# A change to a kernel

A Trainium2 kernel in raw Bass. Each change is traced through the code before it is run; then its result is given, and at the end why.

## The inputs

The reference program's inputs, by name, type and shape:

~~~text
x: float32 [6250, 128]
src: int32 [206250]
dst: int32 [206250]
edge_attr_48: float32 [206250, 48]
L0_gnn_w_self: float32 [128, 128]
L0_gnn_w_neigh: float32 [128, 128]
L0_gnn_b_neigh: float32 [128]
L1_gnn_Wl: float32 [128, 128]
L1_gnn_bl: float32 [128]
L1_gnn_Wr: float32 [128, 128]
L1_gnn_gn_weight: float32 [128]
L1_gnn_gn_bias: float32 [128]
L1_gnn_mean_scale: float32 [128]
L2_gnn_W: float32 [3, 128, 128]
L2_gnn_att_src: float32 [3, 4, 32]
L2_gnn_att_dst: float32 [3, 4, 32]
L2_gnn_bias: float32 [3, 128]
L3_gnn_u: float32 [64, 16]
L3_gnn_W1: float32 [288, 256]
L3_gnn_b1: float32 [256]
L3_gnn_W2: float32 [256, 128]
L3_gnn_b2: float32 [128]
~~~

## The kernel

This version passes the check below. Parts that the changes do not touch are left out, as marked.

~~~python
from collections import namedtuple
from contextlib import ExitStack
import concourse.bass as bass
from concourse import mybir
P = 128
D = 128
HEADS = 4
HC = D // HEADS
HW = HC + 1
AW = HEADS * HW
ROW = AW + HEADS
LAYERS = 3
# ... lines 13 to 16 left out
GROUP = 32
# ... lines 18 to 26 left out
STATS_LAYERS = 2
# ... lines 28 to 36 left out
FAR = -1.0e30
# ... lines 38 to 56 left out
def build_graph_network(nc, g, a, out):
# ... lines 58 to 77 left out
    with ExitStack() as ctx:
# ... lines 79 to 85 left out
        bank = ctx.enter_context(nc.psum_tensor("bank", [P, 8, 512], F32))
# ... lines 87 to 89 left out
        arena = sb("arena", [P, ARENA])
        taken = [0]
        def carve(size):
            taken[0] += size
            return arena[:, taken[0] - size:taken[0]]
        x_mem = sb("x_mem", [P, max(NT * D, P * KB + 2 * CELL_GROUP)])
        X = x_mem[:, 0:NT * D].rearrange("p (t d) -> p t d", d=D)
        H = carve(NT * ROW).rearrange("p (t w) -> p t w", w=ROW)
        acc = sb("acc", [P, NT * ROW])
        dst_local = sb("dst_local", [P, NR + 2 * GROUP])
        src_of = sb("src_of", [P, NR + 2 * GROUP])
        last_edge = sb("last_edge", [P, NR + 2 * GROUP], BF16)
        offsets = sb("offsets", [64, NR + 2 * GROUP], I32)
        dst_score = sb("dst_score", [P, NT * HEADS])
        dst_parts = sb("dst_parts", [P, NT * PARTS * HEADS], BF16)
        gathered = carve(2 * GROUP * ROW).rearrange("p (k w) -> p k w", w=ROW)
        pick = carve(GROUP * P).rearrange("p (k e) -> p k e", e=P)
        staged_idx = sb("staged_idx", [P, 2 * GROUP], I32)
        pick_dist = sb("pick_dist", [P, ROUND, P], BF16)
        node_stat = sb("node_stat", [P, 6, NT])
        degree, inv_degree, has_edge, no_edge_far, real_node, rows_before = (
            node_stat[:, k, :] for k in range(6))
        last_row = sb("last_row", [P, NT], I32)
        ident = sb("ident", [P, P])
        col256 = sb("col256", [P, 2 * P])
        col_index = col256[:, 0:P]
        KEYS = max(2 * P, CELLS * PAIR)
        key_line = sb("key_line", [P, KEYS], BF16)
        ident_bf = sb("ident_bf", [P, P], BF16)
        rel_node = sb("rel_node", [P, CG + 2])
        acc_at = sb("acc_at", [1, CG + 4], I32)
        tri = sb("tri", [P, P])
        ones = sb("ones", [P, P])
        part_index = sb("part_index", [P, 1])
        w_self = sb("w_self", [D, D])
        w_neigh = sb("w_neigh", [D, D])
        w_l = sb("w_l", [D, D])
        w_r = sb("w_r", [D, D])
        w_att = sb("w_att", [D, LAYERS, D + 2 * HEADS])
        att_vec = sb("att_vec", [D, LAYERS, 2 * HEADS])
        w1 = sb("w1", [P, 4, HID])
        w2 = sb("w2", [P, 2, D])
        bias_row = sb("bias_row", [1, D])
        node_bias = sb("node_bias", [P, 2, D])
        att_bias = sb("att_bias", [P, LAYERS, D])
        norm_par = sb("norm_par", [P, 3, D])
        u0 = sb("u0", [UD, 1])
        b1 = sb("b1", [P, 2])
        WEIGHTS = 2 * LAYERS * HEADS + 18 + LAYERS
        GW = TG * D
        scratch_mem = carve(SCRATCH)
        def over(start, parts, *shape):
            size = 1
            for n in shape:
                size *= n
            v = scratch_mem[0:parts, start:start + size]
            return v.rearrange("p (a b) -> p a b", a=shape[0]) if len(shape) == 2 else v
        xc, sq, xn, tr_a, tr_b = (over(n * GW, P, TG, D) for n in range(5))
        tr_c = over(5 * GW, EA, TG, P)
        cat = over(6 * GW, P, TG, 3 * EA)
        ln_stats = sb("ln_stats", [P, TG, 6])
        ln_mean_var = sb("ln_mean_var", [P, TG, 2])
        ln_root = sb("ln_root", [P, 2, TG])
        ln_coef = sb("ln_coef", [P, 2, TG])
        rest = sb("rest", [P, TG, HEADS])
        minus_one = sb("minus_one", [P, 1])
        minus_part = sb("minus_part", [P, 1])
        ea_in = x_mem[0:2 * EA, 0:2 * SCAN].rearrange("p (b e) -> p b e", b=2)
        ea_max = x_mem[0:2 * EA, 2 * SCAN:3 * SCAN]
        ea_sum = x_mem[0:2 * EA, 3 * SCAN:4 * SCAN]
        ea_flag = x_mem[0:2 * EA, 4 * SCAN:6 * SCAN].bitcast(BF16).rearrange("p (b m e) -> p b m e", b=2, m=2)
        ea_out = x_mem[:, 6 * SCAN:6 * SCAN + 4 * SCAN_CHUNKS * 2 * EA].rearrange(
            "p (b s c w) -> p b s c w", b=2, s=2, c=SCAN_CHUNKS)
        half_of = sb("half_of", [2, 2 * EA], BF16)
        bound = sb("bound", [P, 2], I32)
        bound_f = sb("bound_f", [P, 4])
        on_bound = sb("on_bound", [P, 2, NT])
        carry_diag = sb("carry_diag", [EA, 2 * EA])
        carry_row = sb("carry_row", [P, 2 * EA])
        start_flag = over(0, GROUP, 2, HEADS * P)
# ... lines 170 to 176 stand in the diff
        carry_f = sb("carry_f", [HEADS, GROUP + 1])
        carry_b = sb("carry_b", [HEADS, GROUP + 1])
        cross = sb("cross", [HEADS, 2, GROUP])
        pick_t = scratch_mem[:, 3968:3968 + GROUP * P // 2].bitcast(BF16).rearrange("p (k e) -> p k e", k=GROUP)
        log_scale = sb("log_scale", [1, HEADS])
        old_scale = sb("old_scale", [P, HEADS])
        acc_f = acc[:, :]
        big = gathered[:, :, :].rearrange("p a b -> p (a b)")
        at = 2 * NB * P
        sd_row = big[:, at:at + NB * SD_W].bitcast(I32).rearrange("p (k c) -> p k c", k=NB)
        dst_row = big[:, at + NB * SD_W:at + NB * (SD_W + P + 1)].rearrange("p (k c) -> p k c", k=NB)
        def part(n):
            return big[:, n * NB * P:(n + 1) * NB * P]
        src_now, edge_now, edge_before = (part(n).bitcast(I32).rearrange("p (k c) -> p k c", k=NB) for n in (2, 3, 4))
        edge_cmp = part(1).bitcast(I32).rearrange("p (k c) -> p k c", k=NB)
        sel = part(0)[:, 0:4 * P].rearrange("p (r q) -> p r q", r=4)
        pick_f = pick[:, :, :].rearrange("p a b -> p (a b)")
        cells = pick_f[:, 0:2 * NB * P].rearrange("p (k c) -> p k c", k=NB)
        src_row, is_last = (pick_f[:, n * NB * P:(n + 1) * NB * P].rearrange("p (k c) -> p k c", k=NB) for n in (0, 1))
        flag_a, flag_b = (scratch_mem[:, 5 * GW + n * NB * P // 2:5 * GW + (n + 1) * NB * P // 2].bitcast(BF16)
                          .rearrange("p (k c) -> p k c", k=NB) for n in range(2))
        change = scratch_mem[:, 0:NB * (P + 1)].rearrange("p (k c) -> p k c", k=NB)
        half = NB * (P + 1) + P
        dst_bf = scratch_mem[:, half:half + NB * P // 2].bitcast(BF16).rearrange("p (k c) -> p k c", k=NB)
        dst_tail = scratch_mem[0:GROUP, half + NB * P // 2:half + (NB + 1) * P // 2].bitcast(BF16)
        tile_cols = over(half + (NB + 1) * P // 2, P, NB, 33)
        w_turned = over(4 * GW, P, LAYERS, P)
        cell_now = [acc_f[:, n * NB * P:(n + 1) * NB * P].bitcast(I32).rearrange("p (k c) -> p k c", k=NB)
                    for n in range(2)]
        hot_lo = acc_f[:, 0:2 * NB * P].rearrange("p (k c) -> p k c", c=P)
        hot_hi = acc_f[:, 2 * NB * P:2 * NB * P + NB * (KB + NB)].rearrange("p (k c) -> p k c", k=NB)
        CELL_HOMES, first = [], 0
        for home in (acc, dst_local, src_of):
            n = min(KB - first, (NT * ROW if home is acc else NR) // (2 * P))
            if n:
                CELL_HOMES.append((first, n, home[:, 0:2 * P * n].rearrange("p (k c) -> p k c", k=n)))
            first += n
        assert first == KB
        def cell_row(k):
            for first, n, rows in CELL_HOMES:
                if first <= k < first + n:
                    return rows[:, k - first, :]
        key_lo = x_mem[:, 0:P * KB].bitcast(BF16)
        now = x_mem[:, P * KB:P * KB + 2 * CELL_GROUP].bitcast(BF16).rearrange("p (b x s) -> p b x s", b=2, x=2)
        taken[0] = 0
        Hp = carve(NT * PW // 2 + NT * PW % 2).bitcast(BF16)[:, 0:NT * PW].rearrange("p (t w) -> p t w", w=PW)
        cell_mem = [carve(BW // 2).bitcast(BF16) for _ in range(BUFS)]
        hot_src = carve(RING * P // 2).bitcast(BF16).rearrange("p (r e t) -> p r e t", e=P, t=PAIR)
        hot_cell = carve(RING * CELLS // 2).bitcast(BF16).rearrange("p (r e t) -> p r e t", e=CELLS, t=PAIR)
        place = carve(2 * P)
        folded = carve(D + 2)
        assert taken[0] <= ARENA
        masks_row = scratch_mem[0:1, 0:3 * (NR + GROUP)].rearrange("p (m n) -> p m n", m=3)
        line_a, line_b, line_c, line_d = (acc[0:1, n * NR:(n + 1) * NR] for n in range(4))
        end_cols = sb("end_cols", [P, 2, NB])
        att_w = big[:, NT * D:NT * (D + 6 * HEADS)].rearrange("p (m t h) -> p m t h", m=6, h=HEADS)
        X_LAST = big[:, 0:NT * D].rearrange("p (t d) -> p t d", d=D)
        x_last_flat = big[:, 0:NT * D]
        EARLY = GROUP * ROW // D
        x_flat = x_mem[:, 0:NT * D]
        h_flat = H[:, :, :].rearrange("p t w -> p (t w)")
        xn_flat = xn[:, :, :].rearrange("p t d -> p (t d)")
        node_stats_in = x_mem[:, 0:NT * 2 * EA].rearrange("p (t w) -> p t w", w=2 * EA)
        bound_part = x_mem[:, NT * 2 * EA:NT * 2 * EA + TG * EA].rearrange("p (t w) -> p t w", w=EA)
        hid = pick_f[:, 0:2 * TG * P].rearrange("p (m n) -> p m n", m=2)
        cross_rows = sb("cross_rows", [GROUP, 2 * HEADS])
        iota_nodes = sb("iota_nodes", [P, NT], I32)
        SLOTS = KB + NB
        pro = sb("pro", [P, 7, SLOTS])
        slot_no, hist, total, upto, chunk_of, step_of, tmp = (pro[:, n, :] for n in range(7))
        merge = sb("merge", [P, 3, 2, NB])
        merge_at, merge_hi, merge_lo = (merge[:, n, :, :] for n in range(3))
        win = over(4 * GW + LAYERS * P, P, 4, PER_BLOCK * KB).rearrange("p n (r k) -> p n r k", r=PER_BLOCK)
        chunk_idx = sb("chunk_idx", [P, SLOTS], I32)
        int_tmp = sb("int_tmp", [P, 2, NB], I32)
        win_i = over(4 * GW + LAYERS * P + 4 * PER_BLOCK * KB, P, PER_BLOCK * KB).bitcast(I32)
        sub_at = sb("sub_at", [P, 5])
        iota_i = over(GW, P, KEYS).bitcast(I32)
        quad = over(GW + 4 * P, P, P + 1)
        quad_i = over(GW + 6 * P - 16, P, P + 1).bitcast(I32)
        line_i = over(2 * GW + P, P, KEYS).bitcast(I32)
# ... lines 258 to 290 left out
        att = sems("att", "staged picked rows_loaded turned dst_scored summed added flags0 flags1 "
                          "scored score_rows firsts ends crossed cross_rows maxima max_back shifted prob "
# ... lines 293 to 309 left out
        SCANS_PER_GROUP = SCANS // (STATS_LAYERS * NG)
        assert SCANS_PER_GROUP * STATS_LAYERS * NG == SCANS and SCANS_PER_GROUP == 2
# ... lines 312 to 329 left out
        def _(sp):
# ... lines 331 to 425 left out
            def load_flags(slot, b):
                for view, col in ((start_flag, 0), (end_flag, 1)):
# ... lines 428 to 437 left out
            for n in range(LAYERS):
# ... lines 439 to 441 left out
                if n < STATS_LAYERS:
# ... lines 443 to 446 left out
                for it in range(PAIRS - 1):
                    for b in range(2):
# ... lines 449 to 453 left out
                        if n < STATS_LAYERS:
                            for q in range(2):
                                scan_loads(n, it * 2 + b + 1, q)
                if n < STATS_LAYERS:
# ... lines 458 to 475 left out
        def _(pool):
# ... lines 477 to 538 left out
            for n in range(LAYERS):
# ... lines 540 to 553 left out
                if n < LAYERS - 1:
# ... lines 555 to 557 left out
                    if n == STATS_LAYERS - 1:
# ... lines 559 to 573 left out
        def _(act):
# ... lines 575 to 691 left out
            for n in range(LAYERS):
# ... lines 693 to 710 left out
                def act_group(it, b, head, ahead):
# ... lines 712 to 714 left out
                    for q in range(RNG):
                        if n < STATS_LAYERS and q == 2:
                            scan_copy(n, g, 0, 0)
                            scan_copy(n, g, 0, 1)
                        if n < STATS_LAYERS and q == 3:
# ... lines 720 to 722 left out
                        if n < STATS_LAYERS and q == 3:
# ... lines 724 to 777 left out
        def _(pe):
# ... lines 779 to 956 left out
            for n in range(LAYERS):
# ... lines 958 to 980 left out
                if n == STATS_LAYERS:
# ... lines 982 to 990 left out
                def turn_ends(head):
                    pe.wait_ge(att.firsts, head + 1)
                    pe.sem_inc(pe_tick, 1)
                    pe.transpose(bank[0:HEADS, 2, ENDS_AT:ENDS_AT + GROUP], seg_f[:, P - 1::P],
                                 ident[0:GROUP, 0:GROUP])
                    pe.transpose(bank[0:HEADS, 2, ENDS_AT + GROUP:ENDS_AT + 2 * GROUP], seg_m[:, 0::P],
                                 ident[0:GROUP, 0:GROUP]).then_inc(att.ends, 1)
                def turn_crossings(head):
# ... lines 999 to 1001 left out
                    pe.transpose(bank[0:GROUP, 2, CROSS_AT + HEADS:CROSS_AT + 2 * HEADS], cross[:, 1, :],
                                 ident[0:HEADS, 0:HEADS]).then_inc(att.cross_rows, 1)
                def turn_maxima(head):
                    pe.wait_ge(att.maxima, head + 1)
                    pe.sem_inc(pe_tick, 1)
                    for h in range(HEADS):
                        mm = pe.transpose(bank[:, 3, BACK_AT + h * GROUP:BACK_AT + (h + 1) * GROUP],
                                          seg_m[:, h * P:(h + 1) * P], ident[0:GROUP, 0:GROUP])
# ... lines 1010 to 1029 left out
                def pe_group(it, b, head, ahead):
# ... lines 1031 to 1034 left out
                    for m in range(NBATCH):
# ... lines 1036 to 1044 left out
                        if n < STATS_LAYERS and m >= 4:
# ... lines 1046 to 1106 left out
        def _(dve):
# ... lines 1108 to 1269 left out
            dve.memset(change[:, :, 0:1], FAR)
            dve.memset(change[:, :, P:P + 1], FAR)
            dve.tensor_scalar(change[:, :, 1:P], is_last[:, :, 0:P - 1], FAR, None, ALU.mult).then_inc(pre.changes, 1)
# ... lines 1273 to 1412 left out
            dve.tensor_scalar(no_edge_far, has_edge, 1.0, -FAR, ALU.subtract, ALU.mult)
# ... lines 1414 to 1435 left out
            dve.memset(masks_row, FAR)
# ... lines 1437 to 1448 left out
            dve.tensor_scalar(masks_row[:, 0, 0:NR], line_a[:, 0:NR], 1.0, -FAR, ALU.subtract, ALU.mult)
            dve.tensor_scalar(masks_row[:, 1, 0:NR], line_c, 1.0, -FAR, ALU.subtract, ALU.mult)
            dve.tensor_scalar(masks_row[:, 2, 0:NR - 1], line_d[:, 0:NR - 1], 1.0, -FAR, ALU.subtract, ALU.mult
# ... lines 1452 to 1476 left out
                dve.wait_ge(n2.gelu, i + 1 + FREE)
                dve.sem_inc(dve_tick, 1)
                return dve.tensor_tensor(xc[:, :, :], xc[:, :, :], acc_t[:, bass.ds(i * TG, TG), 0:D], ALU.add)
            def sum_f_before_last(i):
                if not (isinstance(i, int) and i == NTG - 1):
                    sum_f(i)
                    then()
            dve.memset(xc[:, :, :], 0.0)
            over_groups(dve, ((keep_both, 1), (sum_f_before_last, 0)))
            dve.wait_ge(n2.gelu, NTG + FREE)
            mask_padding()
            then()
            sum_f(NTG - 1).then_inc(n2.gathered_sums, 1)
            dve.wait_ge(n2.colsum, 1)
            dve.scalar_tensor_tensor(out=tr_b[:, 2, :], in0=bank[:, 6, 0:D], scalar=1.0 / g.nodes,
                                     in1=norm_par[:, 2, :], op0=ALU.mult, op1=ALU.mult)
            then()
            def centre(i):
                out_group = acc_t[:, bass.ds(i * TG, TG), 0:D]
                return dve.tensor_tensor(out_group, out_group, tr_b[:, 2, :].unsqueeze(1).to_broadcast([P, TG, D]),
                                         ALU.subtract)
            def sum_squares(i):
                dve.wait_ge(n2.squares, i + 1)
                return dve.tensor_tensor(xn[:, :, :], xn[:, :, :], tr_a[:, :, :], ALU.add)
            dve.wait_ge(n2.joined, NTG)
            dve.memset(xn[:, :, :], 0.0)
            if NTG > 1:
                centre(0).then_inc(n2.centred, 1)
            if NTG > 2:
                with dve.Fori(0, NTG - 2) as i:
                    centre(i + 1).then_inc(n2.centred, 1)
                    sum_squares(i).then_inc(n2.summed, 1)
                    then()
            centre(NTG - 1)
            then()
            mask_padding().then_inc(n2.centred, 1)
            for i in range(max(NTG - 2, 0), NTG):
                then()
                sums = sum_squares(i)
                sums.then_inc(n2.summed if i < NTG - 1 else n2.gathered_sums, 1)
            dve.wait_ge(n2.colsum, 2)
            dve.tensor_scalar(tr_b[:, 1, :], bank[:, 7, 0:D], 1.0 / g.nodes, EPS, ALU.mult, ALU.add
                              ).then_inc(n2.colvar, 1)
            dve.wait_ge(n2.colroot, 1)
            dve.reciprocal(tr_b[:, 1, :], tr_b[:, 3, :])
            then()
            dve.tensor_tensor(tr_b[:, 0, :], tr_b[:, 1, :], norm_par[:, 0, :], ALU.mult).then_inc(n2.norm_ready, 1)
            then()
            def table_parts(k, i):
                scores = bank[:, 4, 0:TG * 2 * HEADS].rearrange("p (t h) -> p t h", t=TG)
                dst_scores = scores[:, :, HEADS:2 * HEADS]
                dve.wait_ge(tab.product, k * NTG + i + 1)
                dve.sem_inc(dve_tick, 1)
                dve.tensor_copy(score_t[:, bass.ds(i * TG, TG), :], dst_scores)
                dve.tensor_copy(H[:, bass.ds(i * TG, TG), AW:ROW], scores[:, :, 0:HEADS])
                dve.tensor_copy(H[:, bass.ds(i * TG, TG), 0:AW].rearrange(
                    "p t (h c) -> p t h c", h=HEADS)[:, :, :, HC],
                    ones[:, 0:TG * HEADS].rearrange("p (t h) -> p t h", t=TG))
                dve.tensor_copy(rest[:, :, :], dst_scores)
                dve.tensor_copy(parts_t[:, bass.ds(i * TG, TG), 0, :], dst_scores).then_inc(tab.parts, 1)
                for part_no in range(1, PARTS):
                    then()
                    dve.tensor_tensor(rest[:, :, :], rest[:, :, :],
                                      parts_t[:, bass.ds(i * TG, TG), part_no - 1, :], ALU.subtract)
                    then()
                    done = dve.tensor_copy(parts_t[:, bass.ds(i * TG, TG), part_no, :], rest[:, :, :])
                then()
            def normed(i):
                dve.wait_ge(n2.x_done, i + 1)
                dve.sem_inc(dve_tick, 1)
                norm_var(i)
            over_groups(dve, ((normed, 2), (lambda i: norm_coef(i, 2 * NTG), 2), (lambda i: table_parts(0, i), 0)))
            dve.wait_ge(tab.rows, NTG + FREE)
            dve.memset(acc[:, :], 0.0)
            dve.memset(cross[:, :, :], 0.0)
            dve.memset(log_scale[:, :], 0.0)
            dve.wait_ge(st.x_kept, 16)
            dve.memset(ea_max[:, SCAN - 1:SCAN], EDGE_START)
            dve.memset(ea_sum[:, SCAN - 1:SCAN], 0.0).then_inc(st.scanned, FREE)
            then()
# ... lines 1557 to 1562 stand in the diff
                dve.memset(carry_f[:, :], FAR)
                dve.memset(carry_b[:, :], FAR)
                def group_rows(b):
                    return gathered[:, b * GROUP:(b + 1) * GROUP, :]
                def score_edges(head, b, use):
                    dve.wait_ge(att.dst_scored, head + 1)
                    dve.sem_inc(dve_tick, 1)
                    dve.tensor_reduce(raw[:, :, :], edp, AX.X, ALU.add)
                    then()
                    dve.wait_ge(att_gathered[n][b], 16 * GROUP + use * (16 * GROUP))
                    dve.sem_inc(dve_tick, 1)
                    dve.tensor_tensor(raw[:, :, :], raw[:, :, :],
                                      group_rows(b)[:, :, AW:ROW].rearrange("p s h -> p h s"), ALU.add)
                    then()
                    dve.scalar_tensor_tensor(out=score[:, :, :], in0=raw[:, :, :], scalar=SLOPE,
                                             in1=raw[:, :, :], op0=ALU.mult, op1=ALU.max
                                             ).then_inc(att.scored, 1)
# ... lines 1580 to 1588 stand in the diff
                    dve.tensor_tensor_scan(carry_f[:, 1:GROUP + 1], masks[:, b, 1, 0:GROUP],
                                           bank[0:HEADS, 2, ENDS_AT:ENDS_AT + GROUP], carry_f[:, 0:1],
                                           ALU.add, ALU.max)
                    dve.tensor_tensor_scan(carry_b[:, 0:GROUP][:, ::-1], masks[:, b, 2, 0:GROUP][:, ::-1],
                                           bank[0:HEADS, 2, ENDS_AT + GROUP:ENDS_AT + 2 * GROUP][:, ::-1], FAR,
                                           ALU.add, ALU.max)
                    then()
                    dve.tensor_tensor(cross[:, 0, :], carry_f[:, 0:GROUP], masks[:, b, 0, 0:GROUP], ALU.add)
                    dve.tensor_tensor(cross[:, 1, :], carry_b[:, 1:GROUP + 1], masks[:, b, 0, 1:GROUP + 1],
                                      ALU.add).then_inc(att.crossed, 1)
                def last_scans(head, b):
                    dve.wait_ge(att.cross_rows, head + 1)
# ... lines 1601 to 1616 stand in the diff
                    dve.tensor_tensor(score[:, :, :], score[:, :, :], back, ALU.subtract
                                      ).then_inc(att.shifted, 1)
                    dve.tensor_tensor(log_scale[:, :], cross_rows[0:1, 0:HEADS],
                                      bank[0:1, 3, BACK_AT:BACK_AT + P:GROUP], ALU.subtract
                                      ).then_inc(att.log_scale, 1)
                    dve.tensor_tensor(group_rows(b)[:, :, AW:ROW].rearrange("p s h -> p h s"), back,
                                      last_edge[:, bass.ds(slot, GROUP)].unsqueeze(1)
                                      .to_broadcast([P, HEADS, GROUP]), ALU.mult).then_inc(att.used, 1)
                def rescale(G, slot):
                    _, at = nc.values_load_multi_w_load_instructions(
                        offsets[0:1, bass.ds(slot, 1)], engines=[DVE_E], min_val=0, max_val=(NT - 1) * ROW,
                        skip_runtime_bounds_check_because=BOUNDED)
                    then()
                    dve.wait_ge(att.scale, G + 1)
                    first = acc[:, bass.ds(at[0], AW)].rearrange("p (h c) -> p h c", h=HEADS)
                    dve.tensor_tensor(first, first, old_scale[:, :].unsqueeze(2).to_broadcast([P, HEADS, HW]),
                                      ALU.mult).then_inc(att.added, 1)
                    dve.wait_ge(att.prob, G + 1)
                tile_at = [None] * BATCH
                def weigh(G, b, m):
                    batch_rows = group_rows(b)[:, m * BATCH:(m + 1) * BATCH, 0:AW].rearrange("p s (h c) -> p s h c", h=HEADS)
                    dve.tensor_tensor(batch_rows, batch_rows,
                                      prob[:, :, m * BATCH:(m + 1) * BATCH].rearrange("p h s -> p s h").unsqueeze(3)
                                      .to_broadcast([P, BATCH, HEADS, HW]), ALU.mult).then_inc(att.weighted, 1)
                def add_batch(G, slot, m):
                    _, at = nc.values_load_multi_w_load_instructions(
                        offsets[0:1, bass.ds(slot + m * BATCH, BATCH)], engines=[DVE_E], min_val=0,
                        max_val=(NT - 1) * ROW, skip_runtime_bounds_check_because=BOUNDED)
                    dve.wait_ge(att.summed, (G + 2) * NBATCH + m + 1)
                    dve.sem_inc(dve_tick, 1)
                    for k in range(BATCH):
                        row = acc[:, bass.ds(at[k], ROW)]
                        then()
                        done = dve.tensor_tensor(row, row, region(m * BATCH + k), ALU.add)
                    done.then_inc(att.added, 1)
                def dve_group(it, b, head, ahead):
                    g = it * 2 + b
                    G = n * NG + g
                    slot = it * (2 * GROUP) + b * GROUP
                    use = it + b
                    rescale(G, slot)
                    weigh(G, b, 0)
                    weigh(G, b, 1)
                    between = head and ahead
                    for m in range(NBATCH):
                        if m + 2 < NBATCH:
                            weigh(G, b, m + 2)
                        add_batch(G, slot, m)
                        if between and m == 0:
                            score_edges(G + 1, 1 - b, use)
                        if between and m == 1:
                            first_scans(G + 1, 1 - b, use)
                        if between and m == 2:
                            carries(G + 1, 1 - b)
                        if between and m == 3:
                            last_scans(G + 1, 1 - b)
                        if between and m == 5:
                            shift_scores(G + 1, 1 - b, slot + GROUP)
                        if n < STATS_LAYERS and m in (2, 4):
                            scan_edges(n, g, m // 2 - 1)
                    if head and not between:
                        score_edges(G + 1, 1 - b, use)
                        first_scans(G + 1, 1 - b, use)
                        carries(G + 1, 1 - b)
                        last_scans(G + 1, 1 - b)
                        shift_scores(G + 1, 1 - b, slot + GROUP)
                    if n == STATS_LAYERS and JOIN_FROM <= g < JOIN_FROM + NTG:
                        join_streams(g - JOIN_FROM)
                if n == STATS_LAYERS:
                    take_carry()
                score_edges(n * NG, 0, 0)
                first_scans(n * NG, 0, 0)
                carries(n * NG, 0)
                last_scans(n * NG, 0)
                shift_scores(n * NG, 0, 0)
                for it in range(PAIRS - 1):
                    for b in range(2):
                        dve_group(it, b, True, True)
                dve_group(PAIRS - 1, 0, True, False)
                dve_group(PAIRS - 1, 1, False, False)
                then()
                dve.wait_ge(att.dst_scored, (n + 1) * NG)
                if n == STATS_LAYERS - 1:
# ... lines 1700 to 1831 left out
~~~

## The check

Each version is built for the chip and then run in the instruction-level simulator with its race detector on. The run must end, and the outputs must be finite and agree with the reference within bounds. A version can fail by a data race, a semaphore race, a deadlock, NaN or inf, wrong values, a read of memory that it has not written, or a refusal by the build. The simulator fills memory that was never written with NaN and refuses most reads of bytes that still belong to an earlier tile.

## Change 1, to the kernel above

~~~diff
--- before.py
+++ after.py
@@ -170,7 +170,6 @@
         end_flag = over(1024, GROUP, 2, HEADS * P)
         seg_f = over(2048, GROUP, 512)
         seg_m = over(2560, GROUP, 512)
-        grp_sb = over(3072, GROUP, 512)
         raw, score = (over(3584 + n * P, P, HEADS, GROUP) for n in range(2))
         prob = bank[:, 1, 0:HEADS * GROUP].rearrange("p (h s) -> p h s", h=HEADS)
         masks = sb("masks", [HEADS, 2, 3, GROUP + 1])
@@ -1557,6 +1556,7 @@
             edp = bank[:, 2, 0:GROUP * PARTS * HEADS].rearrange("p (s m h) -> p h s m", m=PARTS, h=HEADS)
             back = bank[:, 3, BACK_AT:BACK_AT + P].rearrange("p (h s) -> p h s", h=HEADS)
             grp = bank[0:GROUP, 3, :]
+            forward = bank[0:GROUP, 0, :] if n == STATS_LAYERS else seg_f
             for n in range(LAYERS):
                 if n:
                     dve.memset(acc[:, :], 0.0)
@@ -1580,9 +1580,11 @@
                 def first_scans(head, b, use):
                     dve.wait_ge(att_flags[b], 48 * (n * PAIRS + 1) + use * 48)
                     dve.wait_ge(att.score_rows, head + 1)
-                    dve.tensor_tensor_scan(seg_f, start_flag[:, b, :], grp, FAR, ALU.add, ALU.max)
+                    dve.tensor_tensor_scan(forward, start_flag[:, b, :], grp, FAR, ALU.add, ALU.max)
                     then()
-                    dve.tensor_tensor_scan(seg_m[:, ::-1], end_flag[:, b, ::-1], seg_f[:, ::-1], FAR,
+                    if n == STATS_LAYERS:
+                        dve.tensor_copy(seg_f[:, P - 1::P], forward[:, P - 1::P])
+                    dve.tensor_tensor_scan(seg_m[:, ::-1], end_flag[:, b, ::-1], forward[:, ::-1], FAR,
                                            ALU.add, ALU.max).then_inc(att.firsts, 1)
                 def carries(head, b):
                     dve.wait_ge(att.ends, head + 1)
@@ -1601,16 +1603,15 @@
                     dve.sem_inc(dve_tick, 1)
                     dve.tensor_copy(carry_f[:, 0:1], carry_f[:, GROUP:GROUP + 1])
                     dve.tensor_copy(cross_rows[:, :], bank[0:GROUP, 2, CROSS_AT:CROSS_AT + 2 * HEADS])
-                    dve.tensor_copy(grp_sb, grp)
                     then()
-                    dve.tensor_tensor(grp_sb[:, 0::P], grp_sb[:, 0::P], cross_rows[:, 0:HEADS], ALU.max)
+                    dve.tensor_tensor(grp[:, 0::P], grp[:, 0::P], cross_rows[:, 0:HEADS], ALU.max)
                     then()
-                    dve.tensor_tensor(grp_sb[:, P - 1::P], grp_sb[:, P - 1::P], cross_rows[:, HEADS:2 * HEADS],
+                    dve.tensor_tensor(grp[:, P - 1::P], grp[:, P - 1::P], cross_rows[:, HEADS:2 * HEADS],
                                       ALU.max)
                     then()
-                    dve.tensor_tensor_scan(seg_f, start_flag[:, b, :], grp_sb, FAR, ALU.add, ALU.max)
+                    dve.tensor_tensor_scan(forward, start_flag[:, b, :], grp, FAR, ALU.add, ALU.max)
                     then()
-                    dve.tensor_tensor_scan(seg_m[:, ::-1], end_flag[:, b, ::-1], seg_f[:, ::-1], FAR,
+                    dve.tensor_tensor_scan(seg_m[:, ::-1], end_flag[:, b, ::-1], forward[:, ::-1], FAR,
                                            ALU.add, ALU.max).then_inc(att.maxima, 1)
                 def shift_scores(head, b, slot):
                     dve.wait_ge(att.max_back, head + 1)
~~~

### Trace

1. The diff, hunk by hunk.
 - Hunk 1 removes `grp_sb`, scratch columns 3072 to 3583 on 32 partitions.
 - Hunk 2 adds `forward = bank[0:GROUP, 0, :] if n == STATS_LAYERS else seg_f`, one line above `for n in range(LAYERS):`. It touches PSUM bank 0, partitions 0 to 31, or `seg_f`.
 - Hunk 3 makes both scans of `first_scans` use `forward`, and adds, under `if n == STATS_LAYERS:`, a copy of `forward[:, P - 1::P]` into `seg_f`.
 - Hunk 4 drops the copy of `grp`. The two edge corrections now work in place on `grp` (bank 3), and the last scans use `grp` and `forward`.

2. Hunk 1. The printed uses of `grp_sb` are the copy, two corrections and one scan, and all four are replaced. `seg_m` ends at 2560 + 512 = 3072, and `raw` still starts at 3584, so no view moves.

3. Hunk 4, operands. `dve.tensor_tensor(grp[:, 0::P], grp[:, 0::P], cross_rows[:, 0:HEADS], ALU.max)` has one PSUM tensor input and one SBUF input. Its output is fp32 in PSUM, four elements per partition. The Trainium skill's PSUM page allows VectorE at most one PSUM tensor input and requires 4-byte writes, and both rules hold. The scans take a flag row from SBUF and one PSUM input, or two SBUF inputs starting at partition 0. All of these are legal.

4. Hunk 4, order. Does PE overwrite bank 3 while `grp` is still being corrected? `turn_maxima` writes `bank[:, 3, BACK_AT + ...]` after its wait for the maxima. `att.maxima` rises on the last scan, which follows the forward scan that reads `grp` with a `then()` between. Each in-place correction is also followed by `then()`. The cross rows that feed them sit in `cross_rows` before the first `then()`. The in-place edit of bank 3 closes on `.then_inc(att.maxima, 1)`.

5. Hunk 2, evaluation. When is `n` read? The expression stands at the indentation of `edp` and `grp`, outside the layer loop, so it runs once. `forward` is one fixed view for layers 0, 1 and 2. The `if n == STATS_LAYERS` inside `first_scans`, in contrast, reads the closure's `n` at call time: 0, then 1, then 2. The two tests can therefore disagree. The value of `n` above the loop comes from an earlier loop of the same DVE function, in lines left out. With none there, `n` is an unbound local and Python stops the build. The printed lines do not show which, so both bound values are followed.

6. Case one: the earlier `n` is not 2, so `forward` is `seg_f` for every layer. Layers 0 and 1 behave as before: scan into `seg_f`, `then()`, backward scan out of `seg_f`, then `firsts`. At layer 2, `score_edges(n * NG, 0, 0)` is followed by `first_scans(n * NG, 0, 0)`. After `then()` it issues `dve.tensor_copy(seg_f[:, P - 1::P], forward[:, P - 1::P])`, a copy of columns 127, 255, 383 and 511 onto themselves. The very next instruction reads `forward[:, ::-1]`, which is `seg_f`, those four columns included, and its first element is column 511. There is no `then()` between writer and reader. The Trainium skill's VectorE page says that the DRAIN after every DVE op does not make a same-engine read after write safe. This pair is unordered even though the bytes do not change.

7. Case two: the earlier `n` is 2, as a preceding `range(LAYERS)` loop would leave it. Then `forward` is bank 0 in every layer. In layer 0 the first scan writes bank 0, and the guarded copy is skipped because `n` is 0. `turn_ends` then transposes `seg_f[:, P - 1::P]`, which nothing in this layer has written. It holds whatever an earlier phase left in scratch 2048 to 2559. The forward carries are computed from stale numbers, so a segment crossing a row gets a wrong maximum. By itself that gives wrong or missing shifts.

8. Case two, bank 0 in the statistics layers. With `n < STATS_LAYERS`, ACT runs `scan_copy(n, g, 0, 0)` at q == 2, PE has extra work at m >= 4, and DVE runs `scan_edges` at m 2 and 4. The choice of bank 0 only for layer 2 suggests that this traffic uses it, but its operands are left out. In a middle group, `first_scans` stands at m == 1 and `last_scans` at m == 3. Their printed waits are on flags, `score_rows` and `cross_rows`. None names a scan semaphore, so if ACT or PE touches bank 0 partitions 0 to 31, these waits may not order all of it against these writes. The PSUM page calls that a bank collision.

9. Hunk 3, where bank 0 is really used in layer 2. The copy into `seg_f` reads `forward` after `then()`, and the backward scan reads bank 0, not `seg_f`. PE's read of `seg_f` waits for `att.firsts`, carried by the scan issued after the copy on the same engine. VectorE's queue is strict FIFO, and the kernel already lets a later instruction's increment cover an earlier one, as for the two `cross` rows. That part would be sound had the name been chosen inside the loop. A correction to any reading that the copy is always safe: step 6 shows that it is safe only when the two names differ.

10. `last_scans` reuses `forward` with a `then()` before each reader. PE's earlier read of `seg_f` is finished by then, since `att.cross_rows` depends on `att.crossed`, which depends on `att.ends`. Nothing further arises there.

11. Weighing. The fault is that `forward` is chosen once, above the loop over layers. If it resolves to `seg_f`, the layer 2 copy and the following scan form an unordered write and read on every schedule. If it resolves to bank 0, layers 0 and 1 write a bank that the statistics streams probably use, perhaps unordered, beside stale ends that would give wrong values. If `n` is unbound, the build stops. The forecast is a failure, most likely reported first as a data race, with wrong values and a build stop as the lesser possibilities.

Verdict before the run: it fails with a data race (chance of passing: 8 in 100).

### Result

The version failed with a data race.

~~~text
RaceCondition: Single-core race (core 0)
READ(arena) without proper synchronization with prior op WRITE(arena) which is DVE instruction #9248, but this READ is only synchronized with DVE instructions through #9247.
Prior Instruction I-121662 : DVE TensorCopy out=[dt.float32@arena_set+21639:[[26004, 32], [128, 4]]] in=[dt.float32@arena_set+21639:[[26004, 32], [128, 4]]] 
Current Instruction I-121663 : DVE TensorScalarPtr out=[dt.float32@arena_set+22535:[[26004, 32], [-1, 512]]] in=[dt.float32@arena_set+20999:[[26004, 32], [-1, 512]], -1000000000000000000000000000000, dt.float32@arena_set+22023:[[26004, 32], [-1, 512]]] op0=AluOpType.add reverse0=False op1=AluOpType.max reverse1=False apply_transpose=False is_tensor_scalar_addr=False is_scalar_tensor_tensor=True is_tensor_tensor_scan=True negate_second_output=False  update:S[att_firsts]++1
~~~

## Trying a fix

Step 6 found it. I-121662 copies `seg_f`'s four columns (start 21639) onto themselves; I-121663 reads them through `forward` (22023) with no `then()`: #9248 pending, #9247 covered. A repair must choose `forward` per layer; a `then()` alone would leave bank 0 unused.

~~~diff
--- before.py
+++ after.py
@@ -1557,6 +1557,6 @@
             back = bank[:, 3, BACK_AT:BACK_AT + P].rearrange("p (h s) -> p h s", h=HEADS)
             grp = bank[0:GROUP, 3, :]
-            forward = bank[0:GROUP, 0, :] if n == STATS_LAYERS else seg_f
             for n in range(LAYERS):
+                forward = bank[0:GROUP, 0, :] if n == STATS_LAYERS else seg_f
                 if n:
                     dve.memset(acc[:, :], 0.0)
~~~

Inside the loop the name and the guard read the same `n`: layers 0 and 1 keep `seg_f`, and layer 2 copies from bank 0 into `seg_f` while the backward scan reads bank 0. The copy and the scan then share no written bytes. The new risk is that bank 0 is now used: left-out carry, join or late statistics work may touch it unordered. The layer test suggests that it is free, so a pass is more likely. Chance of passing: 77 in 100.

The patched version passed the check.

The run confirms that choosing `forward` inside the loop removes the race, and that bank 0 is free of unordered use in layer 2 in the simulator; the patched version was not run on a chip. The forecast's "The layer test suggests that it is free" was a guess at left-out lines. The patch cures the fault without adding order, and gives up no part of the change.

## Why change 1 failed

The check's rule is that a DVE instruction which reads bytes that an earlier DVE instruction wrote needs a synchronisation between them. The message states it for these two instructions. Before the change, `then()` stood between each forward scan and its reader, and no copy into `seg_f` followed.

By the code, a chip would get the same values here: the copy rewrites each fp32 word with itself, after a `then()` behind the forward scan. Only the checker objects (chip not run).

The trace in hindsight. Steps 5 and 6 decided it: one binding above the loop against a guard read inside it, then the self-copy followed at once by its reader.

The result settles step 5's doubt: `n` was bound, and not to 2, since both instructions name `arena`. Step 7's stale ends and step 8's bank 0 traffic belong to the branch not taken. Both leaned on the omitted earlier value of `n`, and step 8 also guessed at omitted bank 0 operands. The patched version has neither fault, because layers 0 and 1 there use `seg_f`. Its pass also supports step 9's reading of layer 2 in the simulator.

To carry over. When a change picks a buffer by a loop variable, check that the choice is evaluated inside that loop, and that each guard reading the same variable agrees with it. Where the two names can fall together, look for a copy onto itself with an unsynchronised reader right behind it.
